# A change to a kernel

A Trainium2 kernel in raw Bass. Each change is traced through the code before it is run; then its result is given, and at the end why.

## The inputs

From the reference program:

~~~python
kernel_name = 'mk_gnn_preln_d4_gnn_r8_c96fd2'
~~~

The reference program's inputs, by name, type and shape:

~~~text
x: float32 [12500, 96]
src: int32 [200000]
dst: int32 [200000]
edge_attr_96: float32 [200000, 96]
L0_gnn_W0: float32 [2, 96, 96]
L0_gnn_b0: float32 [2, 96]
L0_gnn_W1: float32 [2, 96, 96]
L0_gnn_b1: float32 [2, 96]
L0_gnn_W2: float32 [2, 192, 96]
L0_gnn_b2: float32 [2, 96]
L1_gnn_W: float32 [96, 96]
L1_gnn_b: float32 [96]
L2_gnn_W1: float32 [96, 96]
L2_gnn_b1: float32 [96]
L2_gnn_W2: float32 [96, 96]
L2_gnn_b2: float32 [96]
L2_gnn_W3: float32 [96, 96]
L2_gnn_b3: float32 [96]
L3_gnn_Wm1: float32 [192, 96]
L3_gnn_bm1: float32 [96]
L3_gnn_Wm2: float32 [96, 96]
L3_gnn_bm2: float32 [96]
L3_gnn_Wu1: float32 [192, 96]
L3_gnn_bu1: float32 [96]
L3_gnn_Wu2: float32 [96, 96]
L3_gnn_bu2: float32 [96]
~~~

## The kernel

This version passes the check below. Parts that the changes do not touch are left out, as marked.

~~~python
from contextlib import ExitStack
import concourse.bass as bass
from concourse import mybir
F32 = mybir.dt.float32
I32 = mybir.dt.int32
I16 = mybir.dt.int16
BF16 = mybir.dt.bfloat16
FP8 = mybir.dt.float8e4
U8 = mybir.dt.uint8
ALU = mybir.AluOpType
ACT = mybir.ActivationFunctionType
AX = mybir.AxisListType.X
N, D = 12500, 96
E = 200000
NP, NJ = 125, 100
CH = 10
PAIRS = NJ // CH // 2
P = 128
TPG = 8
GE = P * TPG
GROUPS = -(-E // GE)
LAST = E - GE
MASKED = (GROUPS * GE - E) // TPG
WIN = 128
EXTRA = (N - 1) // WIN
DG = GROUPS // 2
DT = DG * TPG
DB = 50
MB, MR = 7, DT // 7
AC = 5
ACW = NJ // AC * WIN
KW = GE + 2 * P
FAR = -1.0e6
# ... lines 34 to 46 stand in the diff
    order, done = [], 0
    for n in range(eights * TPG):
        order.append(("scatter", n))
        upto = -(-(n + 1) * groups // eights)
        order += [("gather", m) for m in range(done, upto)]
        done = upto
    return order
def build(nc, t, out):
    ctx = ExitStack()
    with ctx:
        def sb(name, shape, dt=F32):
            return ctx.enter_context(nc.sbuf_tensor(name, shape, dt))
        def sem(name):
            return ctx.enter_context(nc.semaphore(name))
# ... lines 61 to 73 left out
        AGG = sb("AGG", [D + 1, N + WIN])
# ... lines 75 to 77 left out
        G = sb("G", [P, 2, TPG, D + 1])
        IDX = sb("IDX", [P, 2, TPG], I32)
        QW = sb("QW", [P, 2, D])
        work = sb("work", [P, 11720])
        CW = CH * D
        XC = work[:, 0:CW]
        SQ = work[:, CW:2 * CW]
        H = [work[:, (2 + k) * CW:(3 + k) * CW] for k in range(2)]
        SW = CH * NP
        AGS = [work[0:D + 1, 4 * CW + k * SW:4 * CW + (k + 1) * SW] for k in range(2)]
        HTS = [work[0:D + 1, 4 * CW + (2 + k) * SW:4 * CW + (3 + k) * SW] for k in range(2)]
        QB = G[:, :, :, :].rearrange("p k i f -> p (k i f)")[:, 0:CW]
        R1 = work[:, 8840:9800]
        XL = [work[:, 9800 + k * CW:9800 + (k + 1) * CW] for k in range(2)]
        AB = [work[:, a:a + ACW // 4].bitcast(U8) for a in (2048, 3328, 4608, 8840, 10120)]
        DSB = work[:, 5888:5888 + 3 * D]
        KB = [work[:, 8840 + k * KW:8840 + (k + 1) * KW] for k in range(2)]
        JUNK = work[:, 2048:2048 + 3 * P // 2].bitcast(BF16)
# ... lines 96 to 104 stand in the diff
        XEQ = work[:, 2200:2200 + GROUPS]
        XM = work[:, 2400:2400 + GROUPS]
        XD = work[:, 2600:2600 + 4 * P].rearrange("p (c k) -> p c k", c=4)
        WR = work[:, 4 * CW:4 * CW + 11 * D].rearrange("p (c f) -> p c f", c=11)
        WTR = work[:, 4 * CW + 11 * D:4 * CW + 11 * D + 4 * P].rearrange("p (c k) -> p c k", c=4)
        MS, MD, MF0, MF1, MF2, MF3 = (work[:, 6300 + k * MB * P:6300 + (k + 1) * MB * P] for k in range(6))
        MT = work[:, 2048:2048 + 2 * DT].rearrange("p (c t) -> p c t", c=2)
        IOI = work[:, 3200:3200 + GROUPS + 1].bitcast(I32)
        small = sb("small", [P, 2 * CH * 4])
        st = [small[:, c * 2 * CH:(c + 1) * 2 * CH] for c in range(4)]
        ident = sb("ident", [P, P])
# ... lines 116 to 121 stand in the diff
        rowf = sb("rowf", [1, 4 * GROUPS])
        rowi = sb("rowi", [1, 2 * GROUPS], I32)
        XI = sb("XI", [1, 3 * P], I32)
        NX = sb("NX", [1, 1], I32)
        DEG = sb("DEG", [P, NJ])
        DINV = sb("DINV", [P, NJ])
        RDEG = sb("RDEG", [P, NJ])
        epsc = sb("epsc", [P, 1])
        zcol = sb("zcol", [P, 1])
        mones = sb("mones", [1, P])
        identb = sb("identb", [P, P], BF16)
        KEYC = sb("KEYC", [P, DT])
        ADDR = sb("ADDR", [P, DT], I32)
# ... lines 135 to 154 left out
        PS = ctx.enter_context(nc.psum_tensor("PS", [P, 8, 512], F32))
# ... lines 156 to 175 left out
        n_lo = sem("n_lo")
# ... lines 177 to 190 left out
        s_store = sem("s_store")
        a_idx = sem("a_idx")
        a_rows = [[sem(f"a_rows{s}{k}") for k in range(2)] for s in range(2)]
        a_oh = sem("a_oh")
        a_sum = sem("a_sum")
# ... lines 196 to 205 stand in the diff
        e_msg = sem("e_msg")
        e_idx, e_oh, e_sum, e_acc = (sem(n) for n in ("e_idx", "e_oh", "e_sum", "e_acc"))
        e_rows = [sem(f"e_rows{k}") for k in range(2)]
        f_idx, f_oh, f_sum, f_acc = (sem(n) for n in ("f_idx", "f_oh", "f_sum", "f_acc"))
        f_rows = [sem(f"f_rows{k}") for k in range(2)]
# ... lines 211 to 221 left out
        d_ld = [sem(f"d_ld{m}") for m in range(AC)]
        d_mm = sem("d_mm")
        d_cp = sem("d_cp")
        d_turn = sem("d_turn")
        d_add = sem("d_add")
# ... lines 227 to 235 stand in the diff
        NCH = NJ // CH
        NONE = "the tables are built on the chip from destinations in range"
        def cols(view, j0, n=CH):
            return view[:, 0:N].rearrange("f (p j) -> f j p", j=NJ)[:, bass.ds(j0, n), :]
        def c3(ap):
# ... lines 241 to 245 left out
        def per_block(v):
            return v.rearrange("p (b j) -> p b j", b=2).unsqueeze(3).to_broadcast([NP, 2, 5, D])
# ... lines 248 to 253 left out
        ET = mybir.EngineType
        @block.sync
        def _(sp):
            for name, dst in (("src", SRC[:, :]), ("dst", DSTI)):
# ... lines 258 to 260 left out
                sp.dma_start(dst[:, (GROUPS - 1) * TPG:GROUPS * TPG],
                             t[name][LAST:E].rearrange("(p i) -> p i", i=TPG)).then_inc(s_edges, 16)
            d2 = t["dst"][0:(GROUPS - 1) * GE].rearrange("(a g k) -> a g k", a=1, k=GE)
            sp.dma_start(BASE_I[:, 0:GROUPS - 1], d2[:, :, 0], allow_slow_non_contiguous=True).then_inc(s_rows, 16)
            sp.dma_start(LAST_I[:, 0:GROUPS - 1], d2[:, :, GE - 1], allow_slow_non_contiguous=True).then_inc(s_rows, 16)
            first = (GROUPS - 1) * GE
# ... lines 267 to 270 left out
            for dst, name in ((MS, "src"), (MD, "dst")):
                sp.dma_start(dst[0:MR, :].bitcast(I32).rearrange("r (b e) -> r b e", b=MB),
                             t[name][0:DT * P].rearrange("(b r e) -> r b e", b=MB, e=P)).then_inc(s_m, 16)
            row = lambda ap: ap.rearrange("(a f) -> a f", a=1)
# ... lines 275 to 282 left out
            for dst, src in ((w_l1[0:D], t["L1_gnn_W"]), (w_l1[D:D + 1], row(t["L1_gnn_b"])),
# ... lines 284 to 290 left out
                sp.dma_start(dst, src).then_inc(s_w, 16)
            for k, name in enumerate(("L2_gnn_b1", "L2_gnn_b2", "L2_gnn_b3")):
                sp.dma_start(b_l2[k], row(t[name]).to_broadcast([P, D])).then_inc(s_w, 16)
            stores = [0]
            def node_stores(phase):
                b, m = phase * NCH, 1 + (PHASES[phase] in ("l0b", "l1"))
                with sp.Fori(0, PAIRS) as i:
                    for k in range(2):
                        c = i * 2 + k
                        sp.wait_ge(n_h, c + (b + 1))
                        sp.dma_start(table_rows[:, bass.ds(c * CW, CW)], H[k][0:NP, :]).then_inc(s_store, 16)
                        if m == 2:
                            sp.dma_start(xres[:, bass.ds(c * CW, CW)], XL[k][0:NP, :]).then_inc(s_store, 16)
# ... lines 304 to 311 left out
            sp.dma_start(keys[0, P:P + DT * P].rearrange("(b r e) -> r b e", b=MB, e=P),
                         MF1[0:MR, :].rearrange("r (b e) -> r b e", b=MB)).then_inc(s_key, 16)
# ... lines 314 to 316 left out
            n_extra = load(sp, ET.SP, NX[0:1, 0:1], EXTRA)
            sp.wait_ge(n_lo, 2 + NCH)
# ... lines 319 to 324 left out
            with sp.If(n_extra > 0):
                sp.wait_ge(x_acc, 1 + EXTRA)
# ... lines 327 to 331 left out
            for phase in range(1, 6):
                node_stores(phase)
                b0 = (phase - 1) * DB
                with sp.If(fast > 0):
                    sp.wait_ge(n_lo, 2 + (phase + 1) * NCH)
                    sp.wait_ge(n_tr, 2 + NCH * max(0, phase - 2))
                    sp.wait_ge(s_scat, 16 * DT)
                    with sp.Fori(0, DB) as d:
                        for m in range(AC):
                            sp.wait_ge(d_mm, d * AC + (b0 * AC + m + 1))
# ... lines 342 to 344 left out
            with sp.Fori(0, PAIRS) as i:
                for k in range(2):
                    c = i * 2 + k
                    sp.wait_ge(n_pqc, c + 3)
                    sp.dma_start(table_rows[:, bass.ds(c * CW, CW)], H[k][0:NP, :]).then_inc(s_store, 16)
                    sp.dma_start(q_rows[:, bass.ds(c * CW, CW)], QB[0:NP, :]).then_inc(s_store, 16)
                    sp.dma_start(xres[:, bass.ds(c * CW, CW)], XL[k][0:NP, :]).then_inc(s_store, 16)
                    sp.wait_ge(s_store, c * 48 + (stores[0] + 3) * 16)
                    sp.sem_inc(n_st, 1)
            stores[0] += 3 * NCH
            sp.wait_ge(s_const, 1)
            sp.dma_start(qtable[N:N + WIN, :], QW[:, 1, :]).then_inc(s_x, 16)
            sp.wait_ge(s_x, 16)
            def attributes(row):
                return t["edge_attr_96"][bass.ds(row, GE), :].rearrange("(p i) f -> p (i f)", i=TPG)
            def edge_loads(g, row, k):
                sp.wait_ge(e_sum, g + 1)
# ... lines 362 to 367 stand in the diff
            edge_loads(GROUPS - 2, (GROUPS - 2) * GE, 0)
            edge_loads(GROUPS - 1, LAST, 1)
            with sp.If(n_extra > 0):
                sp.wait_ge(e_acc, 2 + GROUPS)
                with sp.Fori(0, EXTRA) as j:
                    sp.wait_ge(x_acc, j + (6 * EXTRA + 1))
                    base = load(sp, ET.SP, XI[0:1, bass.ds(j + P, 1)], N - 1)
                    row = load(sp, ET.SP, XI[0:1, bass.ds(j + 2 * P, 1)], LAST)
                    sp.dma_start(ATTR[0], attributes(row)).then_inc(x_ld, 16)
                    sp.dma_start(QW[:, 0, :], qtable[bass.ds(base, WIN), :]).then_inc(x_ld, 16)
            with sp.Fori(0, PAIRS) as i:
                for k in range(2):
                    c = i * 2 + k
                    sp.wait_ge(n_h, c + (7 * NCH + 1))
                    sp.dma_start(out_rows[:, bass.ds(c * CW, CW)], H[k][0:NP, :]).then_inc(s_store, 16)
# ... lines 383 to 385 left out
        def _(pool):
            pool.memset(QW[:, :, :], 0.0).then_inc(s_const, 1)
            pool.memset(AGG[:, :], 0.0).then_inc(s_const, 1)
            pool.memset(G[:, :, :, D:D + 1], 1.0).then_inc(s_const, 1)
# ... lines 390 to 396 left out
            pool.memset(ident[:, :], 0.0).then_inc(s_const, 1)
# ... lines 398 to 400 left out
            pool.wait_ge(s_dv, SETUP_ADDR)
# ... lines 402 to 404 left out
            n_extra = load(pool, ET.Pool, NX[0:1, 0:1], EXTRA)
            def gather(k, i, done):
                pool.indirect_dma_start(G[:, k, i, 0:D], None, table,
                                        bass.IndirectOffsetOnAxis(ap=IDX[:, k, i:i + 1], axis=0)).then_inc(done, 16)
            def group(k, when, idx, done):
                pool.wait_ge(idx, when)
                pool.nop(nofuse=True)
                for i in range(TPG):
                    gather(k, i, done)
# ... lines 414 to 417 left out
            def first_aggregation():
                pool.wait_ge(n_st, 2 + NCH)
# ... lines 420 to 450 left out
            def aggregation(a):
                pool.wait_ge(n_st, 2 + (a + 1) * NCH)
# ... lines 453 to 462 left out
            def edge_network():
                pool.wait_ge(n_st, 2 + 7 * NCH)
# ... lines 465 to 470 left out
            def node(phase):
# ... lines 472 to 474 left out
                def load_x(c, k):
                    pool.wait_ge(n_st, c + (h0 + 1))
                    pool.nop(nofuse=True)
                    pool.dma_start(XL[k][0:NP, :], src[:, bass.ds(c * CW, CW)]).then_inc(n_xl[k], 16)
                def split(c, k):
# ... lines 480 to 483 left out
                    pool.wait_ge(n_lo, c + (h0 + 2))
# ... lines 485 to 488 left out
                    pool.tensor_tensor(parts[:, :, 2, :], c3(R1), parts[:, :, 1, :], ALU.subtract).then_inc(n_lo, 1)
# ... lines 490 to 502 left out
                load_x(NCH - 1, 1)
                split(NCH - 2, 0)
                split(NCH - 1, 1)
            pool.sem_inc(n_lo, 2)
            node(0)
            first_aggregation()
            pool.wait_ge(s_fast, 1)
            fast = load(pool, ET.Pool, FAST[0:1, 0:1], 1)
            for a in range(1, 6):
                node(a)
                aggregation(a)
            node(6)
            edge_network()
            node(7)
        @block.scalar
        def _(act):
            act.sem_inc(n_ev, 1)
            act.sem_inc(n_rel, 1)
            act.sem_inc(n_hts, 1)
            act.wait_ge(s_const, 11)
            act.wait_ge(s_zmem, 1)
            def clear_block(d):
                act.dma_start(amat_rows[bass.ds(d * P, P), :].rearrange("p (m n) -> p m n", m=AC),
                              ZERO.unsqueeze(1).to_broadcast([P, AC, ACW])).then_inc(s_zero, 16)
            with act.Fori(0, EARLY) as d:
                clear_block(d)
            count = {"xc": 0, "ev": 0, "uns": 0}
            def aggregated(a):
                if a == 0:
                    act.wait_ge(a_acc, 2 + GROUPS)
                    with act.If(n_extra > 0):
                        act.wait_ge(x_acc, 1 + EXTRA)
                else:
# ... lines 536 to 538 left out
                    with act.Else():
                        act.wait_ge(a_acc, 2 + (a + 1) * GROUPS)
                        with act.If(n_extra > 0):
                            act.wait_ge(x_acc, 1 + (a + 1) * EXTRA)
            def node(phase):
# ... lines 544 to 549 left out
                def stage(c, k):
# ... lines 551 to 556 left out
                    if clear:
                        act.wait_ge(n_ags, c + (q0 + 1))
                        act.nop(nofuse=True)
                        act.activation(cols(AGG[0:D], c * CH), zcol[0:D, 0:1].unsqueeze(2).to_broadcast([D, CH, NP]),
                                       ACT.Copy).then_inc(n_cleared, 1)
                    if unsplit:
                        stage_input(c + (uns0 + 1), k)
                def step(c, k):
# ... lines 565 to 578 left out
                    act.activation(parts[:, :, 0, :], c3(H[k]), ACT.Copy).then_inc(n_hi, 1)
                    if turn:
                        act.wait_ge(n_tr, c + (ev0 + 3))
                        if name == "l2c":
                            hs = HTS[k][0:D, :].rearrange("f (j p) -> f j p", j=CH)
                            act.wait_ge(n_pqc, c + 1)
                            dst = [hs[:, 0:4, :], hs[:, 4:8, :], hs[:, 8:10, :]]
                        else:
                            dst = [cols(AGG[0:D], c * CH + b, n) for b, n in ((0, 4), (4, 4), (8, 2))]
# ... lines 588 to 592 left out
                def second_part(c):
# ... lines 594 to 598 left out
                    act.activation(parts[:, :, 1, :], c3(R1), ACT.Copy).then_inc(n_mid, 1)
# ... lines 600 to 618 left out
            def index(g, k, when, used, done, first=0):
                act.wait_ge(used, when)
                act.nop(nofuse=True)
                act.activation(IDX[:, k, :], SRC[:, bass.ds(g * TPG + first * TPG, TPG)], ACT.Copy).then_inc(done, 1)
            def first_indices():
# ... lines 624 to 629 left out
                def fill(s, k, landed):
# ... lines 631 to 635 left out
                    act.activation(SVALF[:, k, :], MULT[:, bass.ds(s * TPG, TPG)], ACT.Copy).then_inc(s_val, 1)
                    act.wait_ge(s_val, s + 1)
                    act.nop(nofuse=True)
                    act.activation(SVAL[:, k, :].bitcast(FP8), SVALF[:, k, :], ACT.Copy, saturate=False).then_inc(s_fill, 1)
# ... lines 640 to 657 left out
            def beside_dense(a):
                g0, b0 = (a - 1) * DG, (a - 1) * DB
                def copy_sums(d):
                    act.wait_ge(d_mm, d * AC + (b0 + 2) * AC)
                    act.activation(DSB, PS[:, 2, 0:3 * D], ACT.Copy).then_inc(d_cp, 1)
                for k in range(2):
                    index(k, k, g0 + k + 1, f_sum, f_idx, first=DG)
                with act.Fori(0, DG // 2 - 1) as i:
                    copy_sums(i)
                    for k in range(2):
                        index(i * 2 + (k + 2), k, i * 2 + (g0 + k + 3), f_sum, f_idx, first=DG)
                copy_sums(DG // 2 - 1)
                copy_sums(DG // 2)
# ... lines 671 to 696 stand in the diff
                        act.wait_ge(a_sum, 2 + (a + 1) * GROUPS)
                    else:
                        act.wait_ge(e_sum, 2 + GROUPS)
                    with act.Fori(0, EXTRA) as j:
                        act.wait_ge(x_acc, j + (a * EXTRA + 1))
                        g = load(act, ET.Activation, XI[0:1, bass.ds(j, 1)], GROUPS - 1)
                        act.nop(nofuse=True)
# ... lines 704 to 710 stand in the diff
            first_indices()
            extras(0)
            act.wait_ge(s_dv, DEGREES)
            act.activation(DINV[0:NP, :], DEG[0:NP, :], ACT.Sqrt).then_inc(s_rt, 1)
            act.wait_ge(s_fast, 1)
            fast = load(act, ET.Activation, FAST[0:1, 0:1], 1)
            for a in range(1, 6):
                aggregated(a - 1)
                node(a)
                with act.If(fast > 0):
# ... lines 721 to 729 left out
            with act.Fori(0, PAIRS) as i:
                for k in range(2):
                    c = i * 2 + k
                    act.wait_ge(n_out, c + (6 * NCH + 1))
# ... lines 734 to 740 left out
        def _(dve):
            dve.sem_inc(n_read, 2)
            dve.sem_inc(a_acc, 2)
            dve.memset(work[:, 5408:5408 + ACW // 4], 0.0).then_inc(s_zmem, 1)
            dve.sem_inc(x_acc, 1)
# ... lines 746 to 749 left out
            def link(ins):
                steps[0] += 1
                ins.then_inc(s_dv, 1)
                dve.wait_ge(s_dv, steps[0])
# ... lines 754 to 763 left out
            link(dve.tensor_tensor_scan(C_ROW, ones[0:1, 0:1].to_broadcast([1, GROUPS]), NE_ROW, 0.0,
                                        ALU.mult, ALU.add))
            link(dve.tensor_tensor(CX_ROW, C_ROW, NE_ROW, ALU.subtract))
            link(dve.tensor_copy(NX[0:1, 0:1], C_ROW[:, GROUPS - 1:GROUPS]))
            assert steps[0] == SETUP_ROWS
            dve.wait_ge(s_pe, 1)
            link(dve.tensor_copy(XTAB[:, 0:2, :], PS[:, 0, 0:2 * GROUPS].rearrange("p (c g) -> p c g", c=2)))
            link(dve.tensor_copy(XTAB[:, 2, :], PS[:, 1, 0:GROUPS]))
# ... lines 772 to 777 stand in the diff
            link(dve.tensor_scalar(XEQ, XTAB[:, 0, :], PCOL[:, 0:1], None, ALU.is_le))
            link(dve.reduce_sum(gj, XEQ, AX))
            link(dve.tensor_scalar(XEQ, IOF[:, :], gj, None, ALU.is_equal))
            link(dve.tensor_tensor(XM, XEQ, XTAB[:, 1, :], ALU.mult))
            link(dve.reduce_sum(cx, XM, AX))
            link(dve.tensor_tensor(XM, XEQ, XTAB[:, 2, :], ALU.mult))
            link(dve.reduce_sum(gb, XM, AX))
            link(dve.tensor_tensor(used, PCOL[:, 0:1], XTAB[:, 0, GROUPS - 1:GROUPS], ALU.is_lt))
            link(dve.tensor_tensor(shift, PCOL[:, 0:1], cx, ALU.subtract))
            link(dve.tensor_scalar(shift, shift, 1.0, float(WIN), ALU.add, ALU.mult))
            link(dve.tensor_scalar(four[0], gj, float(GROUPS - 1), None, ALU.min))
            link(dve.tensor_tensor(gb, gb, shift, ALU.add))
            link(dve.tensor_tensor(four[1], gb, used, ALU.mult))
# ... lines 791 to 808 left out
            ms, md, f0, f1, f2, f3 = (v[0:MR, :] for v in (MS, MD, MF0, MF1, MF2, MF3))
            ms, md = ms.bitcast(I32), md.bitcast(I32)
            stt = dve.scalar_tensor_tensor
# ... lines 812 to 834 left out
            for c, dst in enumerate((KEYC[:, :], MT[:, 0, :], MT[:, 1, :])):
                dve.wait_ge(s_pe, 5 + c)
                for b, (b0, b1) in enumerate(((0, 4), (4, MB))):
                    link(dve.tensor_copy(dst[:, b0 * MR:b1 * MR], PS[:, 2 * c + b, 0:(b1 - b0) * MR]))
            link(dve.tensor_scalar(MT[:, 1, :], MT[:, 1, :], float(P * NJ * WIN), None, ALU.mult))
            link(dve.tensor_copy(MT[:, 0, :].bitcast(I32), MT[:, 0, :]))
            link(dve.tensor_copy(MT[:, 1, :].bitcast(I32), MT[:, 1, :]))
            assert steps[0] == SETUP_ADDR
            gap, top, none, ok, mdeg = (okrow[:, k:k + 1] for k in range(5))
            link(dve.tensor_tensor(NE_ROW[:, 0:DG], BASE_F[:, 1:DG + 1], BASE_F[:, 0:DG], ALU.subtract))
            link(dve.reduce_max(gap, NE_ROW[:, 0:DG], AX))
            link(dve.tensor_scalar(gap, gap, 512.0, None, ALU.is_le))
            link(dve.tensor_scalar(top, BASE_F[:, DG:DG + 1], float(DB * WIN), None, ALU.is_lt))
# ... lines 848 to 853 stand in the diff
                link(dve.memset(HTS[k][D:D + 1, :], 1.0))
            dve.sem_inc(s_ready, 1)
            assert steps[0] == SETUP_DONE
            count = {"chain": 0, "xc": 0, "tr": 0, "xl": 0}
            def node(phase):
                name = PHASES[phase] if phase < 7 else "fin"
                ch0, xc0, tr0 = count["chain"], count["xc"], count["tr"]
                q0, h0 = (phase - 1) * NCH, phase * NCH
# ... lines 862 to 866 left out
                def chunk(i, k):
# ... lines 868 to 873 left out
                    def stats(src, view):
# ... lines 875 to 882 left out
                        if view == 4:
                            dve.tensor_tensor(c4(XC), src, per_block(mean), ALU.add).then_inc(n_xc, 1)
                        else:
                            dve.tensor_tensor(c3(XC), src, per_block3(mean), ALU.add).then_inc(n_xc, 1)
                        dve.wait_ge(n_sq, v)
                        dve.reduce_sum(st[1][0:NP, 0:CH], c3(SQ), AX).then_inc(n_var, 1)
                        dve.wait_ge(n_sd, v)
                        then(dve.reciprocal(st[3][0:NP, 0:CH], st[2][0:NP, 0:CH]))
                    def h_free():
                        dve.wait_ge(n_st, c + (h0 + 1))
                        dve.wait_ge(n_tr, c + (tr0 + 1) if turn else tr0 + 2)
                        dve.wait_ge(n_lo, c + (h0 + 1) if name != "fin" else h0 + 2)
# ... lines 895 to 902 left out
                    if name == "l0a":
                        stats(prod, 4)
                        h_free()
                        dve.tensor_tensor(c4(H[k]), prod, per_block(inv), ALU.mult).then_inc(n_h, 1)
                        dve.wait_ge(n_h, c + (h0 + 1))
                        dve.sem_inc(n_read, 1)
                    elif name == "fin":
                        h_free()
                        dve.tensor_tensor(c4(H[k]), xk.rearrange("p (b j f) -> p b j f", b=2, f=D), prod,
                                          ALU.add).then_inc(n_h, 1)
                        dve.wait_ge(n_h, c + (h0 + 1))
                        dve.sem_inc(n_read, 1)
                    else:
                        if name == "l0b":
                            stats(prod, 4)
                            dve.tensor_tensor(c4(XC), prod, per_block(inv), ALU.mult).then_inc(n_read, 1)
                        elif name == "l1":
                            dve.tensor_tensor(c4(XC), prod, per_block(RDEG[0:NP, bass.ds(c * CH, CH)]),
                                              ALU.mult).then_inc(n_read, 1)
                        elif name != "in":
                            dve.tensor_tensor(c4(XC), prod, per_block(dinv), ALU.mult).then_inc(n_read, 1)
# ... lines 924 to 939 left out
                        dve.scalar_tensor_tensor(out=c3(H[k]), in0=c3(XC), scalar=0.0, in1=per_block3(scale),
                                                 op0=ALU.max, op1=ALU.mult).then_inc(n_h, 1)
                        dve.wait_ge(n_h, c + (h0 + 1))
                        if name == "l2c":
                            dve.wait_ge(n_pq, c + 1)
                            dve.wait_ge(n_st, c + (h0 + 2))
                            dve.wait_ge(n_lo, c + (h0 + 3))
# ... lines 947 to 949 left out
                with dve.Fori(0, PAIRS) as i:
# ... lines 951 to 953 left out
                count["chain"] += chain_n * NCH
                count["xc"] += stats_n * NCH
                count["tr"] += turn * NCH
            def one_hot(dst, rel):
                return dve.tensor_tensor(dst, IOF[:, 0:WIN].unsqueeze(1).to_broadcast([P, TPG, WIN]),
                                         rel.unsqueeze(2).to_broadcast([P, TPG, WIN]), ALU.is_equal)
# ... lines 960 to 974 stand in the diff
                                      ALU.mult).then_inc(done, 1)
            def ready(a):
                dve.wait_ge(n_st, 2 + (a + 1) * NCH)
                dve.wait_ge(n_lo, 2 + (a + 1) * NCH)
                dve.wait_ge(n_tr, 2 + count["tr"])
                dve.wait_ge(n_ev, 1 + count["tr"])
                if a:
                    dve.wait_ge(n_cleared, {1: 1, 2: 2, 6: 3}.get(a, 2) * NCH)
            def make(g, k, when, used, done, first=0):
                dve.wait_ge(used, when)
                one_hot(OH[k], REL[:, bass.ds(g * TPG + first * TPG, TPG)]).then_inc(done, 1)
            def add(g, k, v, sums, accs, rows, net=False, first=0, dense=None):
# ... lines 987 to 989 left out
                if dense is not None:
                    dve.wait_ge(d_add, dense)
                accumulate(rows, base, EWIN if net else PS[0:rows, k, 0:WIN]).then_inc(accs, 1)
            def extras(a, rows, net=False):
                with dve.If(n_extra > 0):
                    with dve.Fori(0, EXTRA) as j:
                        v = j + (a * EXTRA + 1)
                        g = load(dve, ET.DVE, XI[0:1, bass.ds(j, 1)], GROUPS - 1)
                        base = load(dve, ET.DVE, XI[0:1, bass.ds(j + P, 1)], N - 1)
                        dve.wait_ge(x_acc, v)
                        dve.tensor_scalar(XREL[:, :], REL[:, bass.ds(g * TPG, TPG)], SHIFT[:, bass.ds(j, 1)], None,
                                          ALU.subtract).then_inc(x_sub, 1)
# ... lines 1002 to 1009 stand in the diff
                        accumulate(rows, base, EWIN if net else PS[0:rows, 0, 0:WIN]).then_inc(x_acc, 1)
                    dve.wait_ge(x_acc, (a + 1) * EXTRA + 1)
            def first_aggregation():
                def values(i, k):
                    dve.wait_ge(s_kb[k], i * 16 + 16)
                    for n in range(TPG):
                        tile = i * (2 * TPG) + (k * TPG + n)
                        dve.wait_ge(s_cnt, tile + 2 * TPG)
                        dve.tensor_scalar(JUNK, KB[k][:, n * P:(n + 3) * P], KEYC[:, bass.ds(tile, 1)], None,
                                          ALU.is_equal, ALU.add, accum_out=MULT[:, bass.ds(tile, 1)]).then_inc(s_cnt, 1)
                ready(0)
                make(0, 0, 1, a_sum, a_oh)
# ... lines 1022 to 1036 left out
            def aggregation(a):
                ready(a)
                with dve.If(fast > 0):
                    g0, b0 = (a - 1) * DG, (a - 1) * DB
                    def add_block(d, v):
# ... lines 1042 to 1045 left out
                        dve.tensor_tensor(block_cols, block_cols, PS[0:D, 3, 0:WIN], ALU.add).then_inc(d_add, 1)
                    def pair(i, last=False):
# ... lines 1048 to 1059 left out
                    pair(DG // 2 - 1, last=True)
                    add_block(DB - 1, g0 + DG)
                with dve.Else():
                    g0 = a * GROUPS
                    make(0, 0, g0 + 1, a_sum, a_oh)
                    with dve.Fori(0, GROUPS // 2 - 1) as i:
                        for k in range(2):
                            g = i * 2 + k
                            make(g + 1, 1 - k, g + (g0 + 2), a_sum, a_oh)
                            add(g, k, g + g0, a_sum, a_acc, D)
                    make(GROUPS - 1, 1, g0 + GROUPS, a_sum, a_oh)
                    add(GROUPS - 2, 0, g0 + GROUPS - 2, a_sum, a_acc, D)
# ... lines 1072 to 1096 stand in the diff
                extras(6, D, net=True)
            node(0)
            n_extra = load(dve, ET.DVE, NX[0:1, 0:1], EXTRA)
            first_aggregation()
# ... lines 1101 to 1106 stand in the diff
            assert steps[0] == DEGREES
            dve.wait_ge(s_rt, 1)
            link(dve.reciprocal(DINV[0:NP, :], DINV[0:NP, :]))
            dve.wait_ge(s_pe, 8)
            link(dve.reduce_max(mdeg, PS[0:1, 7, 0:P], AX))
            link(dve.tensor_scalar(mdeg, mdeg, MULT_MAX, None, ALU.is_le))
            link(dve.tensor_tensor(ok, ok, mdeg, ALU.mult))
# ... lines 1114 to 1120 left out
                aggregation(a)
            node(6)
            edge_network()
            node(7)
        @block.tensor
# ... lines 1126 to 1132 stand in the diff
            pe.matmul(PS[:, 0, 0:2 * GROUPS], ones[0:1, :], rowf[:, 0:2 * GROUPS], start=True, stop=True)
            pe.matmul(PS[:, 1, 0:GROUPS], ones[0:1, :], BASE_F, start=True, stop=True).then_inc(s_pe, 1)
            pe.wait_ge(s_dv, SETUP_EXTRA)
            pe.matmul(PS[:, 2, :], ones[:, :], XD, start=True, stop=True).then_inc(s_pe, 1)
            pe.wait_ge(s_w, 16 * 32)
            for m in range(4):
                last = pe.transpose(PS[0:D, 3, m * P:m * P + D + 1], WR[0:D + 1, m, :], ident[0:D + 1, 0:D + 1])
# ... lines 1140 to 1152 left out
            n_extra = load(pe, ET.PE, NX[0:1, 0:1], EXTRA)
            count = {"tr": 0, "uns": 0}
            def node(phase):
# ... lines 1156 to 1199 left out
                def turned(c, k):
                    pe.wait_ge(n_h, c + (h0 + 1))
                    pe.wait_ge(n_ev, c + (tr0 + 1))
                    if name == "l2c":
                        pe.wait_ge(n_pqc, c + 2)
                    for j in range(CH):
                        last = pe.transpose(PS[0:D, 4 + j // 4, (j % 4) * NP:(j % 4 + 1) * NP],
                                            H[k][0:NP, j * D:(j + 1) * D], ident[0:NP, 0:NP])
                    last.then_inc(n_tr, 1)
                    if name == "l2c":
                        pe.wait_ge(n_ev, c + (tr0 + 2))
                        for half, b0 in ((0, 2 * k), (1, 4)):
                            for j in range(CH):
                                last = pe.matmul(PS[0:NP, b0 + j // 5, (j % 5) * D:(j % 5 + 1) * D],
                                                 HTS[k][0:D, j * NP:(j + 1) * NP],
                                                 w_m1[:, half * D:(half + 1) * D], start=True, stop=True)
                        last.then_inc(n_pq, 1)
                if name == "fin":
                    pe.wait_ge(e_acc, 2 + GROUPS)
                    with pe.If(n_extra > 0):
                        pe.wait_ge(x_acc, 1 + 7 * EXTRA)
# ... lines 1221 to 1224 left out
                else:
# ... lines 1226 to 1230 left out
                    product(NCH - 1, 1)
                    turned(NCH - 2, 0)
                    turned(NCH - 1, 1)
                count["tr"] += turn * NCH
                count["uns"] += NCH * (name in ("l0a", "l0b", "fin"))
            def window_sums(k, rows, done):
                for i in range(TPG):
                    last = pe.matmul(PS[0:rows, k, 0:WIN], G[:, k, i, 0:rows], OH[k][:, i, :],
                                     start=(i == 0), stop=(i == TPG - 1))
                last.then_inc(done, 1)
            def turn_one_hots(k, done):
                for i in range(TPG):
# ... lines 1243 to 1262 stand in the diff
                    for i in range(4 * b, 4 * b + 4):
                        last = pe.matmul(PS[:, OUT_B[b], (i % 4) * D:(i % 4 + 1) * D], RT[:, i * P:(i + 1) * P],
                                         w_m2, start=True, stop=True)
                    last.then_inc(done, 1)
            def message_sums(k, v, msg, done):
                for i in range(TPG):
                    if i % 4 == 0:
                        pe.wait_ge(msg, v + (i // 4 + 1))
                    last = pe.matmul(EWIN, MSG[:, i, :], OH[k][:, i, :], start=(i == 0), stop=(i == TPG - 1))
                last.then_inc(done, 1)
            def group(k, v, landed, rows_sem, oh, sums, accs, rows):
                pe.wait_ge(oh, v + 1)
                pe.wait_ge(rows_sem, landed)
                pe.wait_ge(accs, v + 1)
                window_sums(k, rows, sums)
            def all_groups(a, rows):
# ... lines 1279 to 1282 left out
                with pe.If(n_extra > 0):
                    pe.wait_ge(a_acc, 2 + (a + 1) * GROUPS)
                    with pe.Fori(0, EXTRA) as j:
                        pe.wait_ge(x_oh, j + (a * EXTRA + 1))
                        pe.wait_ge(x_rows[a // 4], j * (16 * TPG) + (a % 4 * EXTRA + 1) * 16 * TPG)
                        window_sums(0, rows, x_sum)
            def with_dense(a):
# ... lines 1290 to 1293 left out
                def dense(d, pieces, later=True):
                    for m in pieces:
# ... lines 1296 to 1304 left out
                        last.then_inc(d_mm, 1)
                def turn_sums(d):
                    pe.wait_ge(d_cp, d + (b0 + 1))
                    pe.wait_ge(d_add, d + (b0 + 1))
                    for m in range(3):
                        last = pe.matmul(PS[0:D, 3, 0:WIN], DSB[:, m * D:(m + 1) * D], ident[:, :],
                                         start=(m == 0), stop=(m == 2))
                    last.then_inc(d_turn, 1)
                pe.wait_ge(n_lo, 2 + (a + 1) * NCH)
                pe.wait_ge(n_read, 2 + a * NCH)
                dense(0, range(AC), later=False)
                with pe.Fori(0, DG // 2) as i:
                    gathered(i, 0)
                    turn_sums(i)
                    dense(i + 1, range(3))
                    gathered(i, 1)
# ... lines 1321 to 1348 stand in the diff
                        pe.wait_ge(x_oh, j + (6 * EXTRA + 1))
# ... lines 1350 to 1357 stand in the diff
            pe.wait_ge(s_dv, DEGREES)
            pe.transpose(PS[0:1, 7, 0:P], col[:, 5:6], ident[:, :]).then_inc(s_pe, 1)
            pe.wait_ge(s_fast, 1)
            fast = load(pe, ET.PE, FAST[0:1, 0:1], 1)
            for a in range(1, 6):
                node(a)
                with pe.If(fast > 0):
# ... lines 1365 to 1390 left out
~~~

## The check

Each version is built for the chip and then run in the instruction-level simulator with its race detector on. The run must end, and the outputs must be finite and agree with the reference within bounds. A version can fail by a data race, a semaphore race, a deadlock, NaN or inf, wrong values, a read of memory that it has not written, or a refusal by the build. The simulator fills memory that was never written with NaN and refuses most reads of bytes that still belong to an earlier tile.

## Change 1, to the kernel above

~~~diff
--- before.py
+++ after.py
@@ -34,13 +34,13 @@
 EPS = 1e-5
 MULT_MAX = 16.0
 SETUP_ROWS = 10
-SETUP_EXTRA = SETUP_ROWS + 4 + 16 + 4
+SETUP_EXTRA = SETUP_ROWS + 5 + 16 + 4
 SETUP_TURNED = SETUP_EXTRA + 3
 SETUP_KEYS = SETUP_TURNED + 6 + 1 + 4
 SETUP_PLACES = SETUP_KEYS + 16
 SETUP_ADDR = SETUP_PLACES + 9
-SETUP_DONE = SETUP_ADDR + 7 + 2
-DEGREES = SETUP_DONE + 4
+SETUP_DONE = SETUP_ADDR + 7 + 2 + 3
+DEGREES = SETUP_DONE + 5
 EARLY, PLAIN = 12, 26
 MG, ME, MIXED = 14, 8, 12
 def mixed_order(groups, eights):
@@ -96,9 +96,9 @@
         ZERO = work[:, 5408:5408 + ACW // 4].bitcast(U8)
         OH = [work[:, k * TPG * WIN:(k + 1) * TPG * WIN].rearrange("p (i w) -> p i w", i=TPG) for k in range(2)]
         ATTR = [work[:, 2048 + k * TPG * D:2048 + (k + 1) * TPG * D] for k in range(2)]
-        OHT = work[:, 3584:3584 + GE]
-        MSG = work[:, 4608:4608 + TPG * D].rearrange("p (i f) -> p i f", i=TPG)
-        PRE = work[:, 5376:5376 + TPG * D].rearrange("p (i f) -> p i f", i=TPG)
+        OHT = [work[:, 3584 + k * GE:3584 + (k + 1) * GE] for k in range(2)]
+        DROW = [work[:, 8840 + k * GE:8840 + (k + 1) * GE].bitcast(I32) for k in range(2)]
+        MSG = work[:, 10888:10888 + TPG * D].rearrange("p (i f) -> p i f", i=TPG)
         RT = work[0:D + 1, 4 * CW + 2 * SW:4 * CW + 2 * SW + GE]
         DSTI = work[:, 0:GROUPS * TPG].bitcast(I32)
         XTAB = work[:, 1600:1600 + 3 * GROUPS].rearrange("p (c g) -> p c g", c=3)
@@ -116,6 +116,7 @@
         ones = sb("ones", [P, P])
         IOF = sb("IOF", [P, GROUPS])
         PCOL = sb("PCOL", [P, 1])
+        PLACE = sb("PLACE", [P, GROUPS])
         SHIFT = sb("SHIFT", [P, P])
         XREL = sb("XREL", [P, TPG])
         col = sb("col", [P, 12])
@@ -196,10 +197,8 @@
         a_acc = sem("a_acc")
         e_attr = [sem(f"e_attr{k}") for k in range(2)]
         e_q = [sem(f"e_q{k}") for k in range(2)]
-        e_turn = sem("e_turn")
+        e_dst = [sem(f"e_dst{k}") for k in range(2)]
         e_oht = sem("e_oht")
-        e_q2e = sem("e_q2e")
-        e_add = sem("e_add")
         e_pre = sem("e_pre")
         e_rel = sem("e_rel")
         e_out = sem("e_out")
@@ -227,9 +226,9 @@
         x_rows = [sem("x_rows0"), sem("x_rows1")]
         x_idx, x_sub, x_oh, x_sum, x_acc = (
             sem(n) for n in ("x_idx", "x_sub", "x_oh", "x_sum", "x_acc"))
-        x_ld, x_turn, x_oht, x_q2e, x_add, x_pre, x_rel, x_out, x_msg = (
-            sem(n) for n in ("x_ld", "x_turn", "x_oht", "x_q2e", "x_add", "x_pre", "x_rel", "x_out", "x_msg"))
-        TURN_B, Q_B, PRE_B, OUT_B = (0, 4), (2, 3), (5, 6), (1, 7)
+        x_ld, x_turn, x_oht, x_pre, x_rel, x_out, x_msg = (
+            sem(n) for n in ("x_ld", "x_turn", "x_oht", "x_pre", "x_rel", "x_out", "x_msg"))
+        TURN_B, PRE_B, OUT_B = (0, 4), ((5, 6), (2, 3)), (1, 7)
         EWIN = PS[0:D, OUT_B[0], 4 * D:4 * D + WIN]
         HE = GE // 2
         PHASES = ["in", "l0a", "l0b", "l1", "l2a", "l2b", "l2c"]
@@ -362,6 +361,9 @@
                 base = load(sp, ET.SP, BASE_I[0:1, bass.ds(g, 1)], N - 1)
                 sp.dma_start(ATTR[k], attributes(row)).then_inc(e_attr[k], 16)
                 sp.dma_start(QW[:, k, :], qtable[bass.ds(base, WIN), :]).then_inc(e_q[k], 16)
+                sp.dma_start(DROW[k], t["dst"][bass.ds(row, GE)].rearrange("(a e) -> a e", a=1).to_broadcast([P, GE])
+                             ).then_inc(e_dst[k], 16)
+            sp.wait_ge(n_lo, 2 + 7 * NCH)
             with sp.Fori(0, GROUPS // 2 - 1) as i:
                 for k in range(2):
                     edge_loads(i * 2 + k, (i * 2 + k) * GE, k)
@@ -671,26 +673,25 @@
             def copy_turned(when, turned, done):
                 act.wait_ge(turned, when)
                 for b in range(2):
-                    last = act.activation(OHT[:, b * HE:(b + 1) * HE], PS[:, TURN_B[b], :], ACT.Copy)
+                    last = act.activation(OHT[0][:, b * HE:(b + 1) * HE], PS[:, TURN_B[b], :], ACT.Copy)
                 last.then_inc(done, 1)
-            def relu(v, pre, done):
+            def relu(v, k, pre, done):
                 for b in range(2):
                     act.wait_ge(pre, v + (b + 1))
-                    act.activation(RT[0:D, b * HE:(b + 1) * HE], PS[0:D, PRE_B[b], :], ACT.Relu,
+                    act.activation(RT[0:D, b * HE:(b + 1) * HE], PS[0:D, PRE_B[k][b], :], ACT.Relu,
                                    bias=bcols[:, 0:1]).then_inc(done, 1)
             def edge_network():
                 index(0, 0, 2, e_sum, e_idx)
                 index(1, 1, 2, e_sum, e_idx)
-                copy_turned(1, e_turn, e_oht)
                 with act.Fori(0, GROUPS // 2 - 1) as i:
                     for k in range(2):
                         g = i * 2 + k
-                        relu(g * 2, e_pre, e_rel)
-                        index(g + 2, k, g * 2 + 2, e_add, e_idx)
-                        copy_turned(g + 2, e_turn, e_oht)
-                relu(GROUPS * 2 - 4, e_pre, e_rel)
-                copy_turned(GROUPS, e_turn, e_oht)
-                relu(GROUPS * 2 - 2, e_pre, e_rel)
+                        index(g + 2, k, g * 2 + 2, e_pre, e_idx)
+                        act.wait_ge(e_out, g * 2 + 2)
+                        relu(g * 2, k, e_pre, e_rel)
+                for g in (GROUPS - 2, GROUPS - 1):
+                    act.wait_ge(e_out, g * 2 + 2)
+                    relu(g * 2, g % 2, e_pre, e_rel)
             def extras(a):
                 with act.If(n_extra > 0):
                     if a < 6:
@@ -704,7 +705,7 @@
                         act.activation(IDX[:, 0, :], SRC[:, bass.ds(g * TPG, TPG)], ACT.Copy).then_inc(x_idx, 1)
                         if a == 6:
                             copy_turned(j + 1, x_turn, x_oht)
-                            relu(j * 2, x_pre, x_rel)
+                            relu(j * 2, 0, x_pre, x_rel)
             node(0)
             act.wait_ge(s_ready, 1)
             n_extra = load(act, ET.Activation, NX[0:1, 0:1], EXTRA)
@@ -772,6 +773,7 @@
             link(dve.tensor_tensor(REL[:, :].rearrange("p (g i) -> p g i", i=TPG),
                                    REL[:, :].rearrange("p (g i) -> p g i", i=TPG),
                                    XTAB[:, 2, :].unsqueeze(2).to_broadcast([P, GROUPS, TPG]), ALU.subtract))
+            link(dve.tensor_scalar(PLACE[:, :], XTAB[:, 2, :], PCOL[:, 0:1], None, ALU.add))
             link(dve.memset(REL[0:MASKED, (GROUPS - 1) * TPG:GROUPS * TPG], FAR))
             gj, cx, gb, used, shift = (col[:, k:k + 1] for k in range(5))
             four = [col[:, 8 + k:9 + k] for k in range(4)]
@@ -848,6 +850,10 @@
             link(dve.tensor_scalar(none, C_ROW[:, GROUPS - 1:GROUPS], 0.0, None, ALU.is_equal))
             link(dve.tensor_tensor(ok, gap, top, ALU.mult))
             link(dve.tensor_tensor(ok, ok, none, ALU.mult))
+            ends = md.rearrange("r (b e) -> r b e", e=P)
+            link(dve.memset(col[:, 6:7], 0.0))
+            link(dve.tensor_tensor(f3[:, 0:MB], ends[:, :, 0], ends[:, :, P - 1], ALU.is_equal))
+            link(dve.reduce_max(col[0:MR, 6:7], f3[:, 0:MB], AX))
             dve.wait_ge(s_addr, 1)
             dve.wait_ge(s_key, 48)
             for k in range(2):
@@ -960,15 +966,9 @@
             def accumulate(rows, base, sums):
                 window = AGG[0:rows, bass.ds(base, WIN)]
                 return dve.tensor_tensor(window, window, sums, ALU.add)
-            def hidden_sum(k, v, q2e, done):
+            def messages(k, v, outs, done, first=0):
                 for b in range(2):
-                    dve.wait_ge(q2e, v + (b + 1))
-                    dve.tensor_tensor(PRE[:, 4 * b:4 * b + 4, :],
-                                      PS[:, Q_B[b], 0:4 * D].rearrange("p (i f) -> p i f", f=D),
-                                      G[:, k, 4 * b:4 * b + 4, 0:D], ALU.add).then_inc(done, 1)
-            def messages(k, v, outs, done):
-                for b in range(2):
-                    dve.wait_ge(outs, v + (b + 1))
+                    dve.wait_ge(outs, v + (b + 1 + first))
                     dve.tensor_tensor(MSG[:, 4 * b:4 * b + 4, :],
                                       PS[:, OUT_B[b], 0:4 * D].rearrange("p (i f) -> p i f", f=D),
                                       ATTR[k][:, 4 * b * D:4 * (b + 1) * D].rearrange("p (i f) -> p i f", f=D),
@@ -1002,8 +1002,6 @@
                         dve.wait_ge(x_sub, v)
                         one_hot(OH[0], XREL[:, :]).then_inc(x_oh, 1)
                         if net:
-                            dve.wait_ge(x_rows[1], j * (16 * TPG) + (2 * EXTRA + 1) * 16 * TPG)
-                            hidden_sum(0, j * 2, x_q2e, x_add)
                             dve.wait_ge(x_ld, j * 32 + 32)
                             messages(0, j * 2, x_out, x_msg)
                         dve.wait_ge(x_sum, v)
@@ -1072,25 +1070,27 @@
                     add(GROUPS - 1, 1, g0 + GROUPS - 1, a_sum, a_acc, D)
                     extras(a, D)
             def edge_network():
-                def hidden(g, k, pair):
-                    dve.wait_ge(e_rows[k], pair * (16 * TPG) + 16 * TPG)
-                    hidden_sum(k, g * 2, e_q2e, e_add)
+                def turned(g, k, pair):
+                    dve.wait_ge(e_dst[k], pair * 16 + 16)
+                    dve.wait_ge(e_pre, g * 2)
+                    dve.tensor_scalar(OHT[k].rearrange("w (i p) -> w i p", i=TPG),
+                                      DROW[k].rearrange("w (p i) -> w i p", i=TPG), PLACE[:, bass.ds(g, 1)], None,
+                                      ALU.is_equal).then_inc(e_oht, 1)
                 def message(g, k, pair):
                     dve.wait_ge(e_attr[k], pair * 16 + 16)
-                    messages(k, g * 2, e_out, e_msg)
+                    messages(k, g * 2, e_out, e_msg, 2)
                 ready(6)
-                make(0, 0, 1, e_sum, e_oh)
-                make(1, 1, 2, e_sum, e_oh)
-                hidden(0, 0, 0)
+                for k in range(2):
+                    turned(k, k, 0)
+                    make(k, k, k + 1, e_sum, e_oh)
                 with dve.Fori(0, GROUPS // 2 - 1) as i:
                     for k in range(2):
                         g = i * 2 + k
+                        turned(g + 2, k, i + 1)
                         message(g, k, i)
-                        hidden(g + 1, 1 - k, i + k)
                         add(g, k, g, e_sum, e_acc, D, net=True)
                         make(g + 2, k, g + 3, e_sum, e_oh)
                 message(GROUPS - 2, 0, GROUPS // 2 - 1)
-                hidden(GROUPS - 1, 1, GROUPS // 2 - 1)
                 add(GROUPS - 2, 0, GROUPS - 2, e_sum, e_acc, D, net=True)
                 message(GROUPS - 1, 1, GROUPS // 2 - 1)
                 add(GROUPS - 1, 1, GROUPS - 1, e_sum, e_acc, D, net=True)
@@ -1101,6 +1101,7 @@
             dve.wait_ge(s_degl, 16)
             dve.wait_ge(s_cnt, DT + 2 * TPG)
             link(dve.reduce_max(col[:, 5:6], MULT[:, :], AX))
+            link(stt(out=col[:, 5:6], in0=col[:, 6:7], scalar=2.0 * MULT_MAX, in1=col[:, 5:6], op0=ALU.mult, op1=ALU.max))
             link(dve.tensor_scalar(RDEG[0:NP, :], DEG[0:NP, :], 1.0, None, ALU.max))
             link(dve.reciprocal(RDEG[0:NP, :], RDEG[0:NP, :]))
             link(dve.tensor_scalar(DEG[0:NP, :], DEG[0:NP, :], 1.0, None, ALU.add))
@@ -1126,7 +1127,7 @@
         def _(pe):
             pe.sem_inc(n_out, 2)
             pe.sem_inc(n_tr, 2)
-            for s, v in ((a_sum, 2), (e_sum, 2), (f_sum, 2), (d_mm, AC)):
+            for s, v in ((a_sum, 2), (e_sum, 2), (f_sum, 2), (e_out, 2), (d_mm, AC)):
                 pe.sem_inc(s, v)
             pe.wait_ge(s_const, 11)
             pe.wait_ge(s_dv, SETUP_ROWS)
@@ -1243,20 +1244,14 @@
                     last = pe.transpose(PS[:, TURN_B[i // 4], (i % 4) * P:(i % 4 + 1) * P], OH[k][:, i, :],
                                         ident[:, :])
                 last.then_inc(done, 1)
-            def q_to_edges(k, done):
-                for i in range(TPG):
-                    last = pe.matmul(PS[:, Q_B[i // 4], (i % 4) * D:(i % 4 + 1) * D], OHT[:, i * P:(i + 1) * P],
-                                     QW[:, k, :], start=True, stop=True)
-                    if i % 4 == 3:
-                        last.then_inc(done, 1)
-            def turn_hidden(v, added, done):
-                for i in range(TPG):
-                    if i % 4 == 0:
-                        pe.wait_ge(added, v + (i // 4 + 1))
-                    last = pe.transpose(PS[0:D, PRE_B[i // 4], (i % 4) * P:(i % 4 + 1) * P], PRE[:, i, :],
-                                        ident[:, :])
-                    if i % 4 == 3:
-                        last.then_inc(done, 1)
+            def hidden(k, done):
+                for b in range(2):
+                    bank = PRE_B[k][b]
+                    pe.matmul(PS[0:D, bank, :], QW[:, k, :], OHT[k][:, b * HE:(b + 1) * HE], start=True, stop=False)
+                    for i in range(4):
+                        last = pe.matmul(PS[0:D, bank, i * P:(i + 1) * P], G[:, k, 4 * b + i, 0:D], ident[:, :],
+                                         start=False, stop=(i == 3))
+                    last.then_inc(done, 1)
             def edge_out(v, rel, done):
                 for b in range(2):
                     pe.wait_ge(rel, v + (b + 1))
@@ -1321,28 +1316,24 @@
                     dense(i + 1, range(3, AC))
                 turn_sums(DB - 1)
             def edge_network():
-                def q_part(g, k, pair):
+                def hidden_layer(g, k, pair):
                     pe.wait_ge(e_oht, g + 1)
                     pe.wait_ge(e_q[k], pair * 16 + 16)
-                    q_to_edges(k, e_q2e)
-                def group(g, k, pair, last=False):
-                    turn_hidden(g * 2, e_add, e_pre)
-                    if not last:
-                        pe.wait_ge(e_oh, g + 2)
-                        turn_one_hots(1 - k, e_turn)
+                    pe.wait_ge(e_rows[k], pair * (16 * TPG) + 16 * TPG)
+                    hidden(k, e_pre)
+                def rest(g, k):
                     pe.wait_ge(e_acc, g + 2)
                     edge_out(g * 2, e_rel, e_out)
-                    if not last:
-                        q_part(g + 1, 1 - k, pair + k)
+                    pe.wait_ge(e_oh, g + 1)
                     message_sums(k, g * 2, e_msg, e_sum)
-                pe.wait_ge(e_oh, 1)
-                turn_one_hots(0, e_turn)
-                q_part(0, 0, 0)
+                hidden_layer(0, 0, 0)
                 with pe.Fori(0, GROUPS // 2 - 1) as i:
                     for k in range(2):
-                        group(i * 2 + k, k, i)
-                group(GROUPS - 2, 0, GROUPS // 2 - 1)
-                group(GROUPS - 1, 1, GROUPS // 2 - 1, last=True)
+                        hidden_layer(i * 2 + k + 1, 1 - k, i + k)
+                        rest(i * 2 + k, k)
+                hidden_layer(GROUPS - 1, 1, GROUPS // 2 - 1)
+                rest(GROUPS - 2, 0)
+                rest(GROUPS - 1, 1)
                 with pe.If(n_extra > 0):
                     pe.wait_ge(e_acc, 2 + GROUPS)
                     with pe.Fori(0, EXTRA) as j:
@@ -1350,8 +1341,8 @@
                         turn_one_hots(0, x_turn)
                         pe.wait_ge(x_oht, j + 1)
                         pe.wait_ge(x_ld, j * 32 + 32)
-                        q_to_edges(0, x_q2e)
-                        turn_hidden(j * 2, x_add, x_pre)
+                        pe.wait_ge(x_rows[1], j * (16 * TPG) + (2 * EXTRA + 1) * 16 * TPG)
+                        hidden(0, x_pre)
                         edge_out(j * 2, x_rel, x_out)
                         message_sums(0, j * 2, x_msg, x_sum)
             all_groups(0, D + 1)
~~~

### Trace

1. The diff, hunk by hunk.
   - Constants: SETUP_EXTRA +1, SETUP_DONE +3, DEGREES +1 more.
   - `work` views: OHT becomes two slots, DROW[k] is new, MSG moves to 10888, PRE goes.
   - New tensor PLACE [P, GROUPS].
   - Semaphores: e_dst[k] new; e_turn, e_q2e, e_add and their x_ twins removed. PRE_B becomes ((5,6),(2,3)).
   - SP: a third load per group into DROW[k], and a wait on n_lo.
   - Activation: `copy_turned` writes OHT[0] and is used in extras only; relu takes k; index waits e_pre; waits on e_out are added.
   - Vector setup: PLACE, then col 6 from `ends`.
   - Vector: `hidden_sum` removed, `messages` gains `first`, extras lose the hidden sum, and edge_network has `turned`.
   - Vector: one `stt` before DEGREES.
   - PE: e_out pre-incremented by 2, `hidden(k, done)`, and a new order in edge_network and extras.

2. Setup counts. PLACE adds one link before SETUP_EXTRA (4 to 5). The memset, tensor_tensor and reduce_max are three links before SETUP_DONE (+3). The `stt` is one link before DEGREES (4 to 5). The constants match. PLACE reads XTAB[:, 2, :], the group base, and adds the partition number, so PLACE[w, g] = base + w. XTAB is written by linked copies earlier. This closes.

3. Does `ends` read bytes that still hold dst, and is f3 free? Both views are live in setup, whose lines between are left out, as are some s_key stores; nothing printed shows a fault. col[:,6:7] is cleared over all partitions, and rows 0 to 111 are then written (DT = 784, MR = 112).

4. Views in columns. CW = 960, SW = 1250, GE = 1024. OH is 0 to 2048, ATTR 2048 to 3584, OHT 3584 to 5632, RT 6340 to 7364, DROW 8840 to 10888, MSG 10888 to 11656, within 11720. No two of these overlap. DROW lies over R1 (8840 to 9800) and XL[0] plus the start of XL[1]. SP waits `n_lo, 2 + 7 * NCH`, raised by the Pool's last subtract that reads R1, and its own xres stores have met their s_store count. The slot is free for the first load.

5. The matmul algebra. `hidden` puts QW[k] (WIN by D) against OHT[k] (WIN by 512) into one bank of 512 fp32 with start=True, then adds four products G.T @ ident into its 128-column pieces with start=False. One start per bank covers all 512 columns, and by the Trainium skill's page "PSUM — Partial Sum Buffer" later matmuls add where the bits are set. Column order: DROW[w, p*8+i] viewed as (i p) matches column i*128+p, as G[:, k, i] does. This closes.

6. RT reuse. Activation waits e_out >= 2g+2 before relu(g). With e_out started at 2, that is edge_out(g-1) finished; for g = 0 it is met at once. `messages(..., 2)` waits e_out >= 2g+3 and 2g+4, the two halves of edge_out(g). This agrees.

7. IDX reuse: index(g+2) waits e_pre >= 2g+2, both halves of hidden(g), which itself came after e_rows[k] for group g. The gathers into G[k] then follow PE's last read of G[k]. This closes.

8. SP loads by hand. `sp.wait_ge(e_sum, g + 1)` heads edge_loads. PE starts e_sum at 2, and each message_sums adds 1.
   - Load 0 needs 1: met. e_dst[0] = 16.
   - Load 1 needs 2: met. e_dst[1] = 16.
   - Load 2 needs 3: it needs message_sums(0) finished.

   The DROW transfer stands after that wait, beside ATTR and QW, so all three come no sooner.

9. Vector prologue by hand. turned(0,0,0) waits e_dst[0] >= 16 and e_pre >= 0: met, e_oht = 1. make(0), turned(1,1,0) and make(1) follow: e_oht = 2, e_oh = 2. PE runs hidden_layer(0), e_pre = 2, then hidden_layer(1), e_pre = 4, and goes on to rest(0). Activation sees e_pre, runs relu(0), and PE's edge_out(0) brings e_out to 4. PE then meets e_oh >= 1 and enters message_sums(0), which waits e_msg >= 1.

10. First loop trip of Vector, i = 0, k = 0, g = 0. The first call is `turned(g + 2, k, i + 1)`, which is turned(2, 0, 1): `dve.wait_ge(e_dst[k], pair * 16 + 16)` with pair = 1 asks e_dst[0] >= 32. Only load 2 can bring e_dst[0] from 16 to 32. Can load 2 run? It needs e_sum >= 3 (step 8). Is there another increment of e_sum? The printed ones are PE's initial 2 and `message_sums(k, g * 2, e_msg, e_sum)`; extras use x_sum. So message_sums(0) must finish.

11. Can message_sums(0) finish without Vector's next call? It waits `pe.wait_ge(msg, v + (i // 4 + 1))` with v = 0: e_msg >= 1, then 2. e_msg is raised by `messages`, called from `message(g, k, i)`, which stands on the Vector stream after turned(2,0,1). Could e_msg be pre-incremented in the left-out setup lines? The thresholds 1 and 2 name the first two writes of MSG, and a head start would let PE read MSG before it is written, so such a line would not fit the passing version. The ring is: Vector waits e_dst[0], SP waits e_sum, PE waits e_msg, Vector has not issued message(0).

12. Does a different interleaving escape? Each engine's stream is in order: the wait on e_dst is in Vector's stream ahead of message(0), and SP's wait on e_sum precedes the DROW load. The values depend on no timing, and `fast` and `n_extra` do not touch this part. In the old order Vector waited for e_attr, e_rows and e_q2e of groups g or g+1 there, and load g+1 needs e_sum >= g+2, group g-1 finished, so the old ring was open. The new call asks for a group two ahead, whose load needs e_sum >= g+3.

13. Remaining places, briefly. The extras hold QW[:, 0], ATTR[0] and OHT[0] from copy_turned, and wait x_rows[1] before `hidden(0, x_pre)`. EWIN in bank 1 columns 384 to 511 and edge_out in columns 0 to 383 are guarded by e_acc >= g+2 as before. PE writes banks 5,6 for slot 0 and 2,3 for slot 1. hidden(g+2) follows e_oht >= g+3, and turned(g+2) only waits for e_pre. Relu(g) could therefore be reading the same banks, but hidden_layer(g+2) stands after rest(g), whose edge_out(g) waits e_rel for both halves. This closes.

14. Weighing. No earlier fault is shown: setup counts agree, and overlaid bytes are ordered. The ring of steps 10 and 11 is met at the first loop trip of the edge network on every schedule. The forecast is a hang there, with Vector on e_dst[0] >= 32, SP on e_sum >= 3 and PE on e_msg >= 1.

Verdict before the run: it deadlocks (chance of passing: 3 in 100).

### Result

The version deadlocked.

~~~text
DeadlockException: Deadlock detected!
simulate(): machine quiescent with 37 timeline(s) still parked — deadlock:
  Core 0: SP waits for PE, PE waits for DVE, DVE waits for SP.
  The program has branches, so an instruction said to be still to come may never run.
  Core 0: SP is stuck at I-13163 (FusedRegOps, just before kernel.py:250): e_sum (Sem158) is 2 and must be >= 3. PE I-12384 (Matmult, kernel.py:1266) would add 1, but comes 7 instructions after I-12376, where PE is stuck; 3 more instructions would add to it.
  Co
~~~

## Trying a fix

Steps 10 to 12 found the ring: SP's e_sum, 2 against 3, is load 2; PE's I-12376 and I-12384 are the first and eighth matmul of `message_sums(0)`. The message is cut. `message` must precede `turned`; Pool's `load_x` must also await the DROW and MSG overlays.

~~~diff
--- before.py
+++ after.py
@@ -516,4 +516,7 @@
             node(6)
             edge_network()
+            pool.wait_ge(e_acc, 2 + GROUPS)
+            with pool.If(n_extra > 0):
+                pool.wait_ge(x_acc, 1 + 7 * EXTRA)
             node(7)
         @block.scalar
@@ -1087,6 +1090,6 @@
                     for k in range(2):
                         g = i * 2 + k
+                        message(g, k, i)
                         turned(g + 2, k, i + 1)
-                        message(g, k, i)
                         add(g, k, g, e_sum, e_acc, D, net=True)
                         make(g + 2, k, g + 3, e_sum, e_oh)
~~~

`message(g)` lets `message_sums(g)` raise e_sum to g+3, so load g+2 lands before `turned(g + 2)`. In `node(7)`, n_st already admits chunks 0 and 1; Pool would likely overwrite DROW and MSG through XL. Waiting on e_acc and x_acc prevents that, and nothing in the edge network needs `node(7)`. Left-out Pool lines and overlays remain the risk. Chance of passing: 80 in 100.

The patched version passed the check.

The pass confirms the new Vector order; the version was not run on a chip. The patch cures the ring but gives up `turned(g + 2)` ahead of `message(g)`. No run shows that the Pool waits are needed. That "n_st already admits chunks 0 and 1" is a guess about `h0`, set in left-out lines. "I-12376" as "the first" matmul is inferred from the message, which puts I-12384 7 instructions after it.

## Why change 1 failed

A load that refills a slot must not wait, through any chain, for work that stands behind its own consumer on that consumer's stream. The rule follows from the in-order streams and counts that depend on no timing, so a chip would hang too (not run). Before the change, Vector's calls ahead of `add(g)` asked for data of groups g and g + 1 only, whose loads need no message that Vector had yet to issue.

The trace in hindsight. The forecast was right, and steps 10 and 11 decided it.

Step 1 is false in one item: it says of the removed semaphores "and their x_ twins". Only `x_q2e` and `x_add` went; `x_turn` stays and the extras still use it. This does not touch the forecast.

Step 13 is false in "turned(g+2) only waits for e_pre". It also waits on `e_dst[k]`, the very wait of step 10.

Step 14's "overlaid bytes are ordered" does not follow from the printed lines. Step 4 ordered only the entry. At the exit, Pool's `node(7)` loads `XL`, which lies over `DROW` and `MSG`. Pool's last gathers are tied by `index` only to `e_pre` of group GROUPS - 3, so no printed line of the failing version holds Pool for the last `turned` and messages. The patched version adds waits on `e_acc` and, with extras, on `x_acc`. This second hazard is only likely, since some Pool lines are left out, and no run showed it.

Step 3 rested on left-out lines, and step 11 partly on the inference that `e_msg` has no head start.

To carry over. When a consumer is moved earlier on its stream, check that the load it waits for does not wait, through any chain, for work that now stands behind that consumer. When its new buffers overlay a later phase's, check the exit as well as the entry.
